# A change to a kernel

A Trainium2 kernel in Tile for eight cores. Each change is traced through the code before it is run; then its result is given, and at the end why.

## The inputs

From the reference program:

~~~python
kernel_name = 'mk_macaron_d1_jaxref_r8_f08bbd'
~~~

The reference program's inputs, by name, type and shape, before any split over the cores:

~~~text
L0_attn_x: bfloat16 [16, 256, 256]
L0_attn_Wq: bfloat16 [2048, 256]
L0_attn_Wk: bfloat16 [512, 256]
L0_attn_Wv: bfloat16 [512, 256]
L0_attn_Wo: bfloat16 [256, 2048]
L0_attn_qn_w: bfloat16 [128]
L0_attn_kn_w: bfloat16 [128]
L0_ffn_gate_w: bfloat16 [256, 768]
L0_ffn_up_w: bfloat16 [256, 768]
L0_ffn_down_w: bfloat16 [768, 256]
L0_ffn_gate_scale: bfloat16 [768]
L0_ffn_up_scale: bfloat16 [768]
L0_ffn_down_scale: bfloat16 [256]
~~~

## The kernel

This version passes the check below. Parts that the changes do not touch are left out, as marked.

~~~python
import numpy as np
import ml_dtypes
import concourse.bass as bass
import concourse.tile as tile
from concourse import mybir
BF = mybir.dt.bfloat16
F32 = mybir.dt.float32
ALU = mybir.AluOpType
ACT = mybir.ActivationFunctionType
PSUM = bass.MemoryType.PSUM
D = 256
T = 256
HD = 128
NH = 16
NKV = 4
I = 768
# ... lines 17 to 21 left out
def _tables():
    inv = 1.0 / 10000.0 ** (np.arange(0, HD, 2, dtype=np.float32) / HD)
    fr = np.arange(T, dtype=np.float32)[:, None] * inv[None, :]
    emb = np.concatenate([fr, fr], axis=-1)
    cs = np.stack([np.cos(emb).T, np.sin(emb).T], axis=1)
    ident = np.eye(HD, dtype=np.float32)
    rot = np.zeros((HD, HD), np.float32)
    for e in range(64):
        rot[e + 64, e] = -1.0
        rot[e, e + 64] = 1.0
    p = np.arange(128)[:, None]
    q = np.arange(64)[None, :]
    m = ((p >= q) & (p <= q + 64)).astype(np.float32)
    m0 = (p <= q).astype(np.float32)
    mask = np.stack([m0, m, m, m], axis=1)
    neg = np.ascontiguousarray((mask.transpose(2, 1, 0) - 1.0) * 1e30)
    b = ml_dtypes.bfloat16
    return (cs.astype(np.float32), np.stack([ident, rot, -rot], axis=1).astype(b), mask.astype(b), neg.astype(b))
def kernel(tc, ins, outs):
    nc = tc.nc
    V, S, G, PE, SP = nc.vector, nc.scalar, nc.gpsimd, nc.tensor, nc.sync
    x, Wq, Wk, Wv, Wo = (ins["L0_attn_" + n] for n in ("x", "Wq", "Wk", "Wv", "Wo"))
    out = outs[0]
    csn, cmn, mkn, ngn = _tables()
    cs_d = nc.inline_tensor(csn, name="cs_tab")
    cm_d = nc.inline_tensor(cmn, name="cm_tab")
    mk_d = nc.inline_tensor(mkn, name="mk_tab")
    ng_d = nc.inline_tensor(ngn, name="ng_tab")
    from contextlib import ExitStack
    es = ExitStack()
    with es:
        cp = es.enter_context(tc.tile_pool(name="const", bufs=1))
        wp = es.enter_context(tc.tile_pool(name="wts", bufs=1))
        tp = es.enter_context(tc.tile_pool(name="tmp", bufs=2))
        pp = es.enter_context(tc.tile_pool(name="ps", bufs=5, space=PSUM))
        ET = mybir.EngineType
        es.enter_context(tc.manual_schedule(engines={ET.PE, ET.Activation, ET.DVE, ET.Pool, ET.SP}))
        def mm_bank(shape, dt=F32):
            return pp.tile(shape, dt, name="mm")
        xt = cp.tile([128, 4, D], BF, name="xt")
        xsrc = x.rearrange("b (t p) d -> b p t d", p=128)
        cm = cp.tile([128, 3, 128], BF, name="cm")
        ident = cm[:, 0, :]
        gu = wp.tile([128, 2, 2, 2, 384], BF, name="gu", tag="rx2")
        gsrc = ins["L0_ffn_gate_w"].rearrange("(k p) (f i) -> f p k i", p=128, f=2)
        usrc = ins["L0_ffn_up_w"].rearrange("(k p) (f i) -> f p k i", p=128, f=2)
        dw = wp.tile([128, NIT, D], BF, name="dw")
        wqn = wp.tile([128, 24, D], BF, name="wqn", tag="rx0")
        won = wp.tile([128, 2, NH * HD], BF, name="won", tag="rx1")
        wqs = Wq.rearrange("(t p) d -> p t d", p=128)
        SP.dma_start(out=xt[:, 0:2], in_=xsrc[0])
        S.dma_start(out=cm[:], in_=cm_d[:])
        SP.dma_start(out=gu[:, 0, 0], in_=gsrc[0])
        S.dma_start(out=gu[:, 0, 1], in_=usrc[0])
        SP.dma_start(out=xt[:, 2:4], in_=xsrc[1])
        S.dma_start(out=gu[:, 1, 0], in_=gsrc[1])
        SP.dma_start(out=gu[:, 1, 1], in_=usrc[1])
        S.dma_start(out=wqn[:, 16:20], in_=Wk.rearrange("(t p) d -> p t d", p=128))
        SP.dma_start(out=dw[:], in_=ins["L0_ffn_down_w"].rearrange("(t p) d -> p t d", p=128))
        S.dma_start(out=wqn[:, 20:24], in_=Wv.rearrange("(t p) d -> p t d", p=128))
        for i in range(4):
            (SP if i % 2 else S).dma_start(out=wqn[:, 4 * i:4 * i + 4], in_=wqs[:, 4 * i:4 * i + 4])
        for t in range(2):
            SP.dma_start(out=won[:, t], in_=Wo.rearrange("(t p) d -> t p d", p=128)[t])
        sml = cp.tile([128, 14], BF, name="sml")
        with nc.allow_non_contiguous_dma(reason="small"):
            G.dma_start(out=sml[:, 0:6], in_=ins["L0_ffn_gate_scale"].rearrange("(t p) -> p t", p=128))
            G.dma_start(out=sml[:, 6:12], in_=ins["L0_ffn_up_scale"].rearrange("(t p) -> p t", p=128))
            G.dma_start(out=sml[:, 12:13], in_=ins["L0_attn_qn_w"].rearrange("(p o) -> p o", o=1))
            G.dma_start(out=sml[:, 13:14], in_=ins["L0_attn_kn_w"].rearrange("(p o) -> p o", o=1))
        mhalf = cp.tile([128, 4], F32, name="mhalf")
        G.memset(mhalf[:], -0.5)
        eps_rms = cp.tile([128, 1], F32, name="eps_rms")
        V.memset(eps_rms[:], RMS_EPS)
        ones = cp.tile([128, 32], BF, name="ones")
        V.memset(ones[:], 1.0)
        def copy(eng, dst, src):
            if eng is S:
                S.copy(dst, src)
            else:
                eng.tensor_copy(out=dst, in_=src)
        class LN:
            def __init__(self, src, tts, dstT, off):
                self.src, self.tts, self.dstT, self.off = src, tts, dstT, off
                n = len(tts)
                self.mv = tp.tile([128, n, 2], F32, name="mv", bufs=3)
                self.ve = tp.tile([128, n], F32, name="ve", bufs=3)
                self.rs = tp.tile([128, n], F32, name="rs", bufs=3)
            def stats(self, j):
                st = tp.tile([128, 6], F32, name="st", bufs=4)
                V.bn_stats(out=st[:], in_=self.src[:, self.tts[j]])
                V.bn_aggr(out=self.mv[:, j], in_=st[:])
            def rstd(self):
                V.tensor_scalar(out=self.ve[:], in0=self.mv[:, :, 1], scalar1=LN_EPS, scalar2=None, op0=ALU.add)
                G.tensor_tensor(out=self.rs[:], in0=self.ve[:], in1=mhalf[:, 0:len(self.tts)], op=ALU.pow)
            def norm(self, again=False):
                if not again:
                    self.xn = [tp.tile([128, D], BF, name="xn", bufs=6) for _ in self.tts]
# ... lines 120 to 135 stand in the diff
        def quant_gu(f):
            src = gu[:, f].rearrange("p i k c -> p (i k c)")
            dst = guq[:, f].rearrange("p i k c -> p (i k c)")
            c = quant_c(src, 1536)
            t = tp.tile([128, 1536], BF, name="qt", bufs=2)
            V.tensor_tensor(out=t[:], in0=src, in1=c[:], op=ALU.add)
            G.tensor_tensor(out=dst[:, 768:], in0=t[:, 768:], in1=c[:, 768:], op=ALU.subtract)
            V.tensor_tensor(out=dst[:, 0:768], in0=t[:, 0:768], in1=c[:, 0:768], op=ALU.subtract)
        wqT = wp.tile([128, 2, 24, 128], BF, name="wqT")
        def transpose_w(t4, eng):
            ps = mm_bank([128, 2, 4, 128], BF)
            for k in range(2):
                for i in range(4):
                    PE.transpose(ps[:, k, i], wqn[:, t4 * 4 + i, k * 128:(k + 1) * 128], ident)
            copy(eng, wqT[:, :, t4 * 4:t4 * 4 + 4], ps[:])
        woT = wp.tile([128, NH, D], BF, name="woT")
        def transpose_wo(h4, eng):
            ps = mm_bank([128, 4, 2, 128], BF)
            for hh in range(4):
                for t in range(2):
                    PE.transpose(ps[:, hh, t], won[:, t, (4 * h4 + hh) * 128:(4 * h4 + hh + 1) * 128], ident)
            copy(eng, woT[:, 4 * h4:4 * h4 + 4], ps[:].rearrange("p h t c -> p h (t c)"))
        class FFN:
            def __init__(self, srcT, res, dst):
# ... lines 160 to 173 stand in the diff
            def down_mm(self, j):
                self.po[j] = po = pp.tile([128, D], F32, name="o", bufs=3)
                for it in range(NIT):
                    PE.matmul(po[:], self.fT[:, it, j * 128:(j + 1) * 128], dwq[:, it], start=it == 0, stop=it == NIT - 1)
            def down_add(self, j):
                V.tensor_tensor(out=self.dst[j], in0=self.po[j][:], in1=self.res[:, j], op=ALU.add)
        xnT1 = cp.tile([128, 2, 512], BF, name="xnT1")
        l0 = LN(xt, (0, 1), xnT1, 0)
        l1 = LN(xt, (2, 3), xnT1, 256)
        S.preload_act_table_set("silu_and_others")
        l0.stats(0)
        l0.stats(1)
        l0.rstd()
        quant_gu(0)
        l0.norm()
        l0.transpose(S)
# ... lines 190 to 198 stand in the diff
        dsb = cp.tile([128, D], BF, name="dsb")
        G.dma_start(out=dsb[:], in_=ins["L0_ffn_down_scale"][:].partition_broadcast(128))
        cs = cp.tile([128, 2, T], F32, name="cs")
        G.dma_start(out=cs[:], in_=cs_d[:])
        mask = cp.tile([128, 4, 64], BF, name="mask")
        G.dma_start(out=mask[:], in_=mk_d[:])
        dq0 = wp.tile([128, NIT * D], BF, name="dq0", tag="rx3")
        dsh = cp.tile([128, D], BF, name="dsh")
        dwq = wp.tile([128, NIT, D], BF, name="dwq")
        dwf = dw[:].rearrange("p a d -> p (a d)")
        dc = quant_c(dwf, NIT * D)
        dt = tp.tile([128, NIT * D], BF, name="qt", bufs=2)
        x1 = cp.tile([128, 4, D], F32, name="x1")
        x2 = cp.tile([128, 4, D], F32, name="x2")
        f0 = FFN(xnT1[:, :, 0:256], xt[:, 0:2], [x1[:, j] for j in (0, 1)])
        f1 = FFN(xnT1[:, :, 256:512], xt[:, 2:4], [x1[:, j] for j in (2, 3)])
        transpose_w(4, S)
        for it in range(3):
            f0.gate_up(it)
        G.tensor_tensor(out=dt[:, 768:], in0=dwf[:, 768:], in1=dc[:, 768:], op=ALU.add)
        G.tensor_tensor(out=dq0[:, 768:], in0=dt[:, 768:], in1=dc[:, 768:], op=ALU.subtract)
        V.tensor_tensor(out=dt[:, 0:768], in0=dwf[:, 0:768], in1=dc[:, 0:768], op=ALU.add)
        V.tensor_tensor(out=dq0[:, 0:768], in0=dt[:, 0:768], in1=dc[:, 0:768], op=ALU.subtract)
        l1.transpose(S)
        for it in range(3, 6):
            f0.gate_up(it)
        transpose_w(5, S)
        V.tensor_scalar(out=dsh[:], in0=dsb[:], scalar1=0.5, scalar2=None, op0=ALU.mult)
        V.tensor_tensor(out=dwq[:], in0=dq0[:].rearrange("p (a d) -> p a d", d=D), in1=dsh[:].unsqueeze(1).to_broadcast([128, NIT, D]), op=ALU.mult)
        for it in range(3):
            f1.gate_up(it)
        f0.down(0)
        xTs, khs, vts, cTs = [], [], [], []
        KEY0 = (0, 0, 64, 128)
        VT = (0, 0, 1, 2)
        for b in range(2):
            khs.append(cp.tile([128, 2, 4, T], BF, name="kh%d" % b))
            xTs.append(cp.tile([128, 2, T], BF, name="xT%d" % b))
            vts.append(cp.tile([128, 3, 512], BF, name="vt%d" % b))
            cTs.append(cp.tile([128, NH, T], BF, name="cT%d" % b))
        w1 = cp.tile([128, 2], F32, name="w1")
        V.tensor_scalar(out=w1[:, 0:1], in0=smf[:, 12:13], scalar1=1.0, scalar2=None, op0=ALU.add)
# ... lines 241 to 265 stand in the diff
            G.memset(sel[32 * h:32 * h + 32, h], 1.0 / 32)
        def pe_broadcast(r, n):
            out = []
            for h2 in range(2):
                ps = mm_bank([128, 2, n])
                for hh in range(2):
                    PE.matmul(ps[:, hh], sel[:, 2 * h2 + hh], r[:], start=True, stop=True)
                out.append(ps)
            return out
        esum = cp.tile([128, 8, 2], F32, name="esum")
        rsum = cp.tile([128, 8], F32, name="rsum")
        tiny = cp.tile([128, 1], F32, name="tiny")
        G.memset(tiny[:], 2.0 ** -62)
        flag = cp.tile([1, 1], mybir.dt.int32, name="flag")
        class Bundle:
            def __init__(self, b, g):
                self.b, self.g = b, g
# ... lines 283 to 324 stand in the diff
                    PE.matmul(ps[:, 0], ident, mk[:, 0, g], start=True, stop=False)
# ... lines 326 to 337 stand in the diff
                        j = 2 * j2 + jj
                        for i in range(2):
# ... lines 340 to 375 stand in the diff
            V.scalar_tensor_tensor(out=dst, in0=rsum[:], scalar=2.0 ** 38, in1=esum[:, :, 0], op0=ALU.is_le, op1=ALU.mult)
        def raise_flag(ok):
            ps = pp.tile([32, 8, 8], F32, name="o", bufs=3)
            PE.matmul(ps[:], ones[:], ok, start=True, stop=True)
            cnt = tp.tile([1, 1], F32, name="cnt", bufs=1)
# ... lines 381 to 394 stand in the diff
                        for i in range(2):
                            PE.matmul(ps[:, j], u.m[:, i, h, 64 * j:64 * j + 64], khs[b][:, i, g, KEY0[j]:KEY0[j] + 128], start=i == 0, stop=i == 1)
                    sm = tp.tile([64, 4, 128], F32, name="sm", tag="qt", bufs=2)
                    V.tensor_tensor(out=sm[:], in0=ps[:], in1=neg[:], op=ALU.add)
                    mx = tp.tile([64, 4], F32, name="mx")
                    V.tensor_reduce(out=mx[:], in_=sm[:], axis=mybir.AxisListType.X, op=ALU.max)
                    V.tensor_tensor(out=sm[:], in0=sm[:], in1=mx[:].unsqueeze(2).to_broadcast([64, 4, 128]), op=ALU.subtract)
                    S.activation(out=sm[:], in_=sm[:], func=ACT.Exp)
# ... lines 403 to 409 stand in the diff
                        PE.transpose(pT[:, j], pb[:, j], cm[0:64, 0, 0:64])
                    S.copy(pt[:, :, h], pT[:])
                for j2 in range(2):
                    ps = mm_bank([128, 2, 4, 64])
                    for jj in range(2):
                        j = 2 * j2 + jj
                        PE.matmul(ps[:, jj], vts[b][:, VT[j], g * 128:(g + 1) * 128], pt[:, j], start=True, stop=True)
# ... lines 417 to 483 stand in the diff
        osrc = out.rearrange("(r b) (t p) d -> b t p r d", b=2, p=128)
        every = [wp.tile([128, 8, D + NOK[i]], BF, name="every%d" % i, tag="rx%d" % i) for i in range(4)]
        def gather(cc, i):
            cc.remote_dma_broadcast_einops(every[i][:], xo[i][:], remote_sem=cc.sems[i], repeat="R p f -> S p R f")
        def store(cc, i):
# ... lines 489 to 536 stand in the diff
                g.down(1)
            with collective() as cc:
                for i in range(4):
                    gather(cc, i)
                for i in range(4):
                    store(cc, i)
~~~

## The check

Each version is built for the chip and then run in the instruction-level simulator with its race detector on. The run must end, and the outputs must be finite and agree with the reference within bounds. A version can fail by a data race, a semaphore race, a deadlock, NaN or inf, wrong values, a read of memory that it has not written, or a refusal by the build. The simulator fills memory that was never written with NaN and refuses most reads of bytes that still belong to an earlier tile. Tile gives a tile its slot at its first write; tiles of one tag take their slots in the order in which the code first writes them, while other ready work may be reordered; a deadlock over slots is found when the kernel is built.

## Change 1, to the kernel above

~~~diff
--- before.py
+++ after.py
@@ -120,16 +120,22 @@
                 for tt, j, xn in zip(self.tts, range(2), self.xn):
                     V.tensor_scalar(out=xn[:], in0=self.src[:, tt], scalar1=self.mv[:, j, 0:1], scalar2=self.rs[:, j:j + 1], op0=ALU.subtract, op1=ALU.mult)
             def transpose(self, eng):
-                ps = mm_bank([128, 2, 2, 128], BF)
-                for j in range(2):
+                self.transpose_mm()
+                self.transpose_copy(eng)
+            def transpose_mm(self):
+                n = len(self.tts)
+                self.ps = ps = mm_bank([128, 2, n, 128], BF)
+                for j in range(n):
                     for k in range(2):
                         PE.transpose(ps[:, k, j], self.xn[j][:, k * 128:(k + 1) * 128], ident)
-                copy(eng, self.dstT[:, :, self.off:self.off + 256].rearrange("p k (j t) -> p k j t", j=2), ps[:])
+            def transpose_copy(self, eng):
+                n = len(self.tts)
+                copy(eng, self.dstT[:, :, self.off:self.off + 128 * n].rearrange("p k (j t) -> p k j t", j=n), self.ps[:])
         U16 = mybir.dt.uint16
         def quant_c(src, n):
-            e = tp.tile([128, n], BF, name="qe", bufs=1)
+            e = tp.tile([128, n], BF, name="qe", tag="m", bufs=3)
             V.tensor_scalar(out=e[:].bitcast(U16), in0=src.bitcast(U16), scalar1=0x7F80, scalar2=None, op0=ALU.bitwise_and)
-            c = tp.tile([128, n], BF, name="qc", bufs=2)
+            c = tp.tile([128, n], BF, name="qc", tag="m", bufs=3)
             V.tensor_scalar(out=c[:], in0=e[:], scalar1=2.0 ** -6, scalar2=24.0, op0=ALU.max, op1=ALU.mult)
             return c
         guq = wp.tile([128, 2, 2, 2, 384], BF, name="guq")
@@ -160,14 +166,15 @@
                 self.srcT, self.res, self.dst = srcT, res, dst
                 self.fT = tp.tile([128, NIT, T], BF, name="fT")
                 self.po = [None, None]
-            def gate_up(self, it):
-                ps = mm_bank([128, 2, T])
+            def gate_up(self, it, j=None):
+                n, lo = (T, 0) if j is None else (128, 128 * j)
+                ps = mm_bank([128, 2, n])
                 for i in range(2):
                     for k in range(2):
-                        PE.matmul(ps[:, i], guq[:, it // 3, i, k, (it % 3) * 128:(it % 3 + 1) * 128], self.srcT[:, k], start=k == 0, stop=k == 1)
-                sg = tp.tile([128, T], BF, name="sg", bufs=3)
+                        PE.matmul(ps[:, i], guq[:, it // 3, i, k, (it % 3) * 128:(it % 3 + 1) * 128], self.srcT[:, k, lo:lo + n], start=k == 0, stop=k == 1)
+                sg = tp.tile([128, n], BF, name="sg%d" % n, bufs=4)
                 S.activation(out=sg[:], in_=ps[:, 0], func=ACT.Silu, scale=gs[:, it:it + 1])
-                V.scalar_tensor_tensor(out=self.fT[:, it], in0=ps[:, 1], scalar=us[:, it:it + 1], in1=sg[:], op0=ALU.mult, op1=ALU.mult)
+                V.scalar_tensor_tensor(out=self.fT[:, it, lo:lo + n], in0=ps[:, 1], scalar=us[:, it:it + 1], in1=sg[:], op0=ALU.mult, op1=ALU.mult)
             def down(self, j):
                 self.down_mm(j)
                 self.down_add(j)
@@ -190,9 +197,9 @@
         l1.stats(0)
         l1.stats(1)
         l1.rstd()
-        quant_gu(1)
         smf = cp.tile([128, 14], F32, name="smf")
         V.tensor_copy(out=smf[:], in_=sml[:])
+        quant_gu(1)
         gs = smf[:, 0:6]
         us = smf[:, 6:12]
         l1.norm()
@@ -241,25 +248,29 @@
         V.tensor_scalar(out=w1[:, 1:2], in0=smf[:, 13:14], scalar1=1.0, scalar2=HD ** -0.5, op0=ALU.add, op1=ALU.mult)
         tabs = cp.tile([128, 2, 2, T], BF, name="tabs")
         l2 = [LN(x1, (2 * b, 2 * b + 1), xTs[b], 0) for b in range(2)]
+        l2[0].stats(0)
         f0.down(1)
-        l2[0].stats(0)
         l2[0].stats(1)
         l2[0].rstd()
         for i in (1, 0):
             G.tensor_scalar(out=tabs[:, i], in0=cs[:], scalar1=w1[:, i:i + 1], scalar2=None, op0=ALU.mult)
         l2[0].norm()
-        for it in range(3, 6):
-            f1.gate_up(it)
+        f1.gate_up(3)
+        f1.gate_up(4)
+        l2[0].transpose_mm()
+        f1.gate_up(5)
         transpose_w(0, S)
-        l2[0].transpose(V)
+        l2[0].transpose_copy(V)
         S.preload_act_table_set("natural_log_exp_and_others")
-        dp = es.enter_context(tc.tile_pool(name="dram", bufs=4, space=bass.MemoryType.DRAM))
-        def row_broadcast(dst, r, n):
+        dp = es.enter_context(tc.tile_pool(name="dram", bufs=12, space=bass.MemoryType.DRAM))
+        def to_dram(r, n):
             d = dp.tile([4, n], BF, name="rd")
             SP.dma_start(out=d[:], in_=r[0:128:32])
+            return d
+        def from_dram(dst, d):
             SP.dma_start(out=dst, in_=d[:].rearrange("h t -> (h t)").partition_broadcast(128))
-        FAST_B = (0, 1, 2, 3, 8, 9)
-        FAST_E = (8, 9)
+        FAST_B = ()
+        FAST_E = ()
         sel = cp.tile([128, 4, 128], BF, name="sel")
         G.memset(sel[:], 0.0)
         for h in range(4):
@@ -283,42 +294,48 @@
                 self.i = 5 * b + (0 if g is None else g + 1)
                 self.wcols = 16 if g is None else 4 * g
                 self.tab = 1 if g is None else 0
-            def A(self):
+                self.fast_b = self.i in FAST_B
+            def A(self, engs=(S, S)):
                 xT = xTs[self.b]
-                self.qb = qb = tp.tile([128, 4, T], BF, name="qb", bufs=5)
-                self.sq = sq = tp.tile([128, 4, T], BF, name="sq", bufs=3)
+                self.qb = qb = tp.tile([128, 4, T], BF, name="qb", bufs=6)
                 for h2 in range(2):
                     ps = mm_bank([128, 2, T])
                     for hh in range(2):
                         for k in range(2):
                             PE.matmul(ps[:, hh], wqT[:, k, self.wcols + 2 * h2 + hh], xT[:, k, 0:T], start=k == 0, stop=k == 1)
-                    S.copy(qb[:, 2 * h2:2 * h2 + 2], ps[:])
-                    (V if self.i in FAST_B else G).tensor_tensor(out=sq[:, 2 * h2:2 * h2 + 2], in0=qb[:, 2 * h2:2 * h2 + 2], in1=qb[:, 2 * h2:2 * h2 + 2], op=ALU.mult)
+                    copy(engs[h2], qb[:, 2 * h2:2 * h2 + 2], ps[:])
+            def square(self, engs=(V, V)):
+                self.sq = sq = tp.tile([128, 4, T], BF, name="sq", bufs=4)
+                for h2 in range(2):
+                    h = slice(2 * h2, 2 * h2 + 2)
+                    engs[h2].tensor_tensor(out=sq[:, h], in0=self.qb[:, h], in1=self.qb[:, h], op=ALU.mult)
             def B(self):
                 ss = pp.tile([128, T], F32, name="o", bufs=3)
                 for h in range(4):
                     PE.matmul(ss[32 * h:32 * h + 32], ones[:], self.sq[:, h], start=True, stop=True, tile_position=(0, 32 * h))
-                ln = tp.tile([128, T], F32, name="ln", bufs=3)
-                r = tp.tile([128, T], BF, name="r", bufs=4)
+                ln = tp.tile([128, T], F32, name="ln", bufs=2)
+                self.r = r = tp.tile([128, T], BF, name="r", bufs=8)
                 S.activation(out=ln[:], in_=ss[:], func=ACT.Ln, scale=1.0 / HD, bias=eps_rms[:])
                 S.activation(out=r[:], in_=ln[:], func=ACT.Exp, scale=-0.5)
-                self.rb = rb = tp.tile([128, 4, T], BF, name="rb", bufs=4)
-                self.r = r
-                if self.i not in FAST_B:
-                    row_broadcast(rb[:].rearrange("p h t -> p (h t)"), r, T)
-            def R(self):
-                self.rb = pe_broadcast(self.r, T)
+                if not self.fast_b:
+                    self.rd = to_dram(r, T)
+            def H(self):
+                if self.fast_b:
+                    self.rb = pe_broadcast(self.r, T)
+                else:
+                    self.rb = tp.tile([128, 4, T], BF, name="rb", bufs=5)
+                    from_dram(self.rb[:].rearrange("p h t -> p (h t)"), self.rd)
             def C(self):
                 qb = self.qb
-                if self.i in FAST_B:
+                if self.fast_b:
                     for h2 in range(2):
                         V.tensor_tensor(out=qb[:, 2 * h2:2 * h2 + 2], in0=qb[:, 2 * h2:2 * h2 + 2], in1=self.rb[h2][:], op=ALU.mult)
                 else:
                     V.tensor_tensor(out=qb[:], in0=qb[:], in1=self.rb[:], op=ALU.mult)
-                self.m = m = tp.tile([128, 2, 4, T], BF, name="m", bufs=3)
+                self.m = m = tp.tile([128, 2, 4, T], BF, name="m", tag="m", bufs=3)
                 V.tensor_tensor(out=m[:], in0=qb[:].unsqueeze(1).to_broadcast([128, 2, 4, T]),
                                 in1=tabs[:, self.tab].unsqueeze(2).to_broadcast([128, 2, 4, T]), op=ALU.mult)
-            def KH(self):
+            def K(self, engs):
                 kh, mk = khs[self.b], self.m
                 for g in range(4):
                     ps = mm_bank([128, 2, T])
@@ -326,12 +343,10 @@
                     PE.matmul(ps[:, 0], cm[:, 1], mk[:, 1, g], start=False, stop=True)
                     PE.matmul(ps[:, 1], ident, mk[:, 1, g], start=True, stop=False)
                     PE.matmul(ps[:, 1], cm[:, 2], mk[:, 0, g], start=False, stop=True)
-                    copy(S, kh[:, :, g], ps[:])
+                    copy(engs[g], kh[:, :, g], ps[:])
             def D(self):
-                if self.g is None:
-                    return self.KH()
                 g, mq, kh = self.g, self.m, khs[self.b]
-                self.pt = pt = tp.tile([128, 4, 4, 64], BF, name="pt", bufs=4)
+                self.pt = pt = tp.tile([128, 4, 4, 64], BF, name="pt", bufs=6)
                 for j2 in range(2):
                     ps = mm_bank([128, 2, 4, 64])
                     for jj in range(2):
@@ -340,36 +355,36 @@
                             PE.matmul(ps[:, jj], kh[:, i, g, KEY0[j]:KEY0[j] + 128], mq[:, i, :, 64 * j:64 * j + 64], start=i == 0, stop=i == 1)
                     S.activation(out=pt[:, 2 * j2:2 * j2 + 2], in_=ps[:], func=ACT.Exp,
                                  accum_out=esum[:, 4 * self.b + g, j2:j2 + 1])
-                    (V if j2 and self.i < 7 else G).tensor_tensor(out=pt[:, 2 * j2:2 * j2 + 2], in0=pt[:, 2 * j2:2 * j2 + 2],
-                                    in1=mask[:, 2 * j2:2 * j2 + 2].unsqueeze(2).to_broadcast([128, 2, 4, 64]), op=ALU.mult)
+            def M(self, engs):
+                for j2 in range(2):
+                    p = self.pt[:, 2 * j2:2 * j2 + 2]
+                    engs[j2].tensor_tensor(out=p, in0=p, in1=mask[:, 2 * j2:2 * j2 + 2].unsqueeze(2).to_broadcast([128, 2, 4, 64]), op=ALU.mult)
             def E(self):
-                if self.g is None:
-                    return
                 pl = pp.tile([128, 256], F32, name="o", bufs=3)
                 for j in range(4):
                     PE.matmul(pl[32 * j:32 * j + 32], ones[:], self.pt[:, j].rearrange("p h q -> p (h q)"), start=True, stop=True, tile_position=(0, 32 * j))
-                ll = tp.tile([128, 256], F32, name="ln", bufs=3)
+                ll = tp.tile([128, 256], F32, name="ln", bufs=2)
                 S.activation(out=ll[:], in_=pl[:], func=ACT.Ln, bias=tiny[:])
-                rl = tp.tile([128, 256], BF, name="r", bufs=4)
+                self.rl = rl = tp.tile([128, 256], BF, name="r", bufs=8)
                 k = 4 * self.b + self.g
                 S.activation(out=rl[:], in_=ll[:], func=ACT.Exp, scale=-1.0, accum_out=rsum[:, k:k + 1])
-                self.rlb = rlb = tp.tile([128, 4, 256], BF, name="rlb", bufs=3)
+                if self.i not in FAST_E:
+                    self.rld = to_dram(rl, 256)
+            def G(self):
+                self.rlb = rlb = tp.tile([128, 4, 256], BF, name="rlb", bufs=5)
                 if self.i in FAST_E:
-                    for j2, ps in enumerate(pe_broadcast(rl, 256)):
+                    for j2, ps in enumerate(pe_broadcast(self.rl, 256)):
                         copy(S, rlb[:, 2 * j2:2 * j2 + 2], ps[:])
                 else:
-                    row_broadcast(rlb[:].rearrange("p h t -> p (h t)"), rl, 256)
-            def F(self):
-                if self.g is None:
-                    return
+                    from_dram(rlb[:].rearrange("p h t -> p (h t)"), self.rld)
+            def F(self, j2):
                 g = self.g
-                for j2 in range(2):
-                    ps = mm_bank([128, 2, 4, 64])
-                    for jj in range(2):
-                        j = 2 * j2 + jj
-                        PE.matmul(ps[:, jj], vts[self.b][:, VT[j], g * 128:(g + 1) * 128], self.pt[:, j], start=True, stop=True)
-                    V.tensor_tensor(out=cTs[self.b][:, 4 * g:4 * g + 4, 128 * j2:128 * j2 + 128].rearrange("p h (j q) -> p j h q", j=2),
-                                    in0=ps[:], in1=self.rlb[:, 2 * j2:2 * j2 + 2].rearrange("p j (h q) -> p j h q", h=4), op=ALU.mult)
+                ps = mm_bank([128, 2, 4, 64])
+                for jj in range(2):
+                    j = 2 * j2 + jj
+                    PE.matmul(ps[:, jj], vts[self.b][:, VT[j], g * 128:(g + 1) * 128], self.pt[:, j], start=True, stop=True)
+                V.tensor_tensor(out=cTs[self.b][:, 4 * g:4 * g + 4, 128 * j2:128 * j2 + 128].rearrange("p h (j q) -> p j h q", j=2),
+                                in0=ps[:], in1=self.rlb[:, 2 * j2:2 * j2 + 2].rearrange("p j (h q) -> p j h q", h=4), op=ALU.mult)
         def check_sums(dst):
             V.tensor_scalar(out=esum[:], in0=esum[:], scalar1=2.0 ** 60, scalar2=None, op0=ALU.is_le)
             V.tensor_tensor(out=esum[:, :, 0], in0=esum[:, :, 0], in1=esum[:, :, 1], op=ALU.mult)
@@ -381,14 +396,14 @@
             V.tensor_reduce(out=cnt[:], in_=ps[0:1].rearrange("p a b -> p (a b)"), axis=mybir.AxisListType.X, op=ALU.min)
             V.tensor_scalar(out=flag[:], in0=cnt[:], scalar1=127.5, scalar2=None, op0=ALU.is_lt)
         def robust_attention(b):
-            neg = tp.tile([64, 4, 128], BF, name="neg", tag="qe", bufs=1)
+            neg = tp.tile([64, 4, 128], BF, name="neg", bufs=1)
             SP.dma_start(out=neg[:], in_=ng_d[:])
             for g in range(4):
                 u = Bundle(b, g)
-                u.i = FAST_B[0]
-                for st in "ABRC":
+                u.fast_b = True
+                for st in "A square B H C".split():
                     getattr(u, st)()
-                pt = tp.tile([128, 4, 4, 64], BF, name="pt", bufs=4)
+                pt = tp.tile([128, 4, 4, 64], BF, name="pt", bufs=6)
                 for h in range(4):
                     ps = mm_bank([64, 4, 128])
                     for j in range(4):
@@ -403,7 +418,7 @@
                     sl = tp.tile([64, 4], F32, name="sl")
                     V.tensor_reduce(out=sl[:], in_=sm[:], axis=mybir.AxisListType.X, op=ALU.add)
                     V.reciprocal(out=sl[:], in_=sl[:])
-                    pb = tp.tile([64, 4, 128], BF, name="pb", tag="qc", bufs=2)
+                    pb = tp.tile([64, 4, 128], BF, name="pb", tag="rb", bufs=5)
                     V.tensor_tensor(out=pb[:], in0=sm[:], in1=sl[:].unsqueeze(2).to_broadcast([64, 4, 128]), op=ALU.mult)
                     pT = mm_bank([128, 4, 64], BF)
                     for j in range(4):
@@ -417,67 +432,30 @@
                     S.copy(cTs[b][:, 4 * g:4 * g + 4, 128 * j2:128 * j2 + 128].rearrange("p h (j q) -> p j h q", j=2), ps[:])
             for j in range(2):
                 wo(b, j)
-        def values(b):
+        def values(b, engs):
             for j in range(3):
                 ps = mm_bank([128, 512])
                 for k in range(2):
                     PE.matmul(ps[:], xTs[b][:, k, 64 * j:64 * j + 128], wqT[:, k, 20:24].rearrange("p a c -> p (a c)"), start=k == 0, stop=k == 1)
-                copy(V if j % 2 else S, vts[b][:, j], ps[:])
+                copy(engs[j], vts[b][:, j], ps[:])
+        wops = {}
+        def wo_mm(b, j, g):
+            tt = 2 * b + j
+            if g == 0:
+                wops[tt] = pp.tile([128, D], F32, name="o", bufs=3)
+            for h in range(4 * g, 4 * g + 4):
+                PE.matmul(wops[tt][:], cTs[b][:, h, j * 128:(j + 1) * 128], woT[:, h], start=h == 0, stop=h == NH - 1)
+        def wo_add(b, j):
+            tt = 2 * b + j
+            V.tensor_tensor(out=x2[:, tt], in0=wops[tt][:], in1=x1[:, tt], op=ALU.add)
         def wo(b, j):
-            tt = 2 * b + j
-            po = pp.tile([128, D], F32, name="o", bufs=3)
-            for h in range(NH):
-                PE.matmul(po[:], cTs[b][:, h, j * 128:(j + 1) * 128], woT[:, h], start=h == 0, stop=h == NH - 1)
-            V.tensor_tensor(out=x2[:, tt], in0=po[:], in1=x1[:, tt], op=ALU.add)
+            for g in range(4):
+                wo_mm(b, j, g)
+            wo_add(b, j)
         us_ = [Bundle(b, g) for b in range(2) for g in (None, 0, 1, 2, 3)]
-        def do(stage, i):
-            if 0 <= i < 10:
-                getattr(us_[i], stage)()
         xnT3 = [cp.tile([128, 2, T], BF, name="xnT3%d" % b) for b in range(2)]
-        l3 = [LN(x2, (2 * b, 2 * b + 1), xnT3[b], 0) for b in range(2)]
-        def f1_down():
-            for j in range(2):
-                f1.down_add(j)
-                l2[1].stats(j)
-            l2[1].rstd()
-        def wo0(j):
-            wo(0, j)
-            l3[0].stats(j)
-            if j:
-                l3[0].rstd()
-        extra = {
-            "fm": lambda: (f1.down_mm(0), f1.down_mm(1)),
-            "fd": f1_down,
-            "l2n": l2[1].norm,
-            "l2t": lambda: l2[1].transpose(S),
-            "v0": lambda: values(0),
-            "v1": lambda: values(1),
-            "w1": lambda: transpose_w(1, V),
-            "w2": lambda: transpose_w(2, V),
-            "w3": lambda: transpose_w(3, V),
-            "o0": lambda: (transpose_wo(0, V), transpose_wo(1, S)),
-            "o1": lambda: (transpose_wo(2, V), transpose_wo(3, V)),
-            "wo0": lambda: wo0(0),
-            "wo1": lambda: wo0(1),
-            "l3n": l3[0].norm,
-            "l3t": lambda: l3[0].transpose(V),
-        }
-        order = """
-            A0 A1 B0 fm R0 C0 B1 R1 w1 C1 fd v0 l2n A2 D0 B2 l2t w2 R2 A3 C2 D1 B3 w3 R3
-            A4 E1 o0 C3 D2 B4
-            A5 o1 E2 D3 B5
-            A6 F1 C4 E3 B6 D4 v1
-            A7 F2 C5 E4 D5 B7
-            A8 F3 C6 B8 D6
-            A9 R8 F4 C7 E6 D7 B9 C8 wo0 R9
-            D8 E7 wo1 C9 F6 D9 E8 l3n F7 E9 l3t
-        """
-        for tok in order.split():
-            if tok in extra:
-                extra[tok]()
-            else:
-                do(tok[0], int(tok[1:]))
-        NOK = (0, 8, 0, 0)
+        l3 = [LN(x2, (tt,), xnT3[tt // 2], tt % 2 * 128) for tt in range(4)]
+        NOK = (0, 0, 8, 0)
         xo = [cp.tile([128, D + NOK[i]], BF, name="xo%d" % i) for i in range(4)]
         g0 = FFN(xnT3[0], x2[:, 0:2], [xo[j][:, 0:D] for j in (0, 1)])
         g1 = FFN(xnT3[1], x2[:, 2:4], [xo[j][:, 0:D] for j in (2, 3)])
@@ -489,48 +467,95 @@
             cc.wait_inc(cc.sems[i], 16, acquire=[every[i][:]])
             SP.dma_start(out=osrc[i // 2, i % 2], in_=every[i][:, :, 0:D])
         collective = lambda: tc.collective(replica_groups=[list(range(8))], shared_outs=[e[:] for e in every], sems=4)
+        def token(k, n, o):
+            if k == "A":
+                us_[n].A(o)
+            elif k == "S":
+                us_[n].square(o)
+            elif k == "K":
+                us_[5 * n].K(o)
+            elif k == "V":
+                values(n, o)
+            elif k == "M":
+                us_[n].M(o)
+            elif k in "BHCDEG":
+                getattr(us_[n], k)()
+            elif k in "Ff":
+                us_[n].F("Ff".index(k))
+            elif k == "w":
+                transpose_w(n, o[0])
+            elif k == "o":
+                transpose_wo(n, o[0])
+            elif k == "x":
+                f1.down_mm(n)
+            elif k == "y":
+                f1.down_add(n)
+                l2[1].stats(n)
+                if n:
+                    l2[1].rstd()
+            elif k == "l":
+                l2[1].norm()
+            elif k == "t":
+                l2[1].transpose(o[0])
+            elif k == "W":
+                tt, g = n // 4, n % 4
+                wo_mm(tt // 2, tt % 2, g)
+                if g == 3:
+                    wo_add(tt // 2, tt % 2)
+                    l3[tt].stats(0)
+                    l3[tt].rstd()
+            elif k == "N":
+                l3[n].norm()
+            elif k == "T":
+                l3[n].transpose(o[0])
+            elif k == "Z":
+                S.preload_act_table_set("silu_and_others")
+            elif k == "q":
+                g0.gate_up(n)
+            elif k == "g":
+                g1.gate_up(n % 6, n // 6)
+        order = """
+            w1:S A0:VS x0 S0:VV A1:SS y0 B0 x1 H0 S1:VV w3:S y1 A2:VS B1 H1 S2:VG A4:VS w2:S S4:VG l o0:V o2:V B2
+            t:V C0 A3:SS H2 S3:GV B4 A5:SS H4 S5:GG A6:VS B3 C1 K0:SSSV B5 D1 H3 S6:GG H5 C2 A7:VS M1:GV B6 S7:GG
+            C4 H6 A8:SV E1 D2 o1:V B7 M2:GV A9:VS D4 V0:SSS G1 C3 H7 S8:GG D3 B8 S9:GG C5 E2 H8 C6 M3:GG K1:VSVS
+            M4:GG B9 C7 G2 D6 H9 E3 o3:V f1 E4 C8 G3 D7 M6:GG G4 V1:SSS F1 f2 M7:GG C9 E6 D8 G6 F2 f3 f4 E7 W4 W5
+            D9 M8:GG F4 F3 W6 M9:GV E8 G7 W7 F6 E9 f6 W0 N1 W1 W2 G8 W3 f7 F7 N0 Z W12 f8 T1:S W8 F8 G9 W13 F9
+            T0:S W9 f9 q4 W10 W11 W14 W15 q0 q1 q3 q2 q5 N2 N3 d0 T2:S T3:V d1 g11 g6 g3 g4 g0 g2 g1 g5 g8 g7 g10
+            g9 d2 d3
+        """
+        toks = [(t[0], t[1:].split(":")) for t in order.split()]
+        toks = [(k, int(a[0] or 0), [{"S": S, "V": V, "G": G}[e] for e in (a[1] if len(a) > 1 else "")]) for k, a in toks]
+        first = [k for k, _, _ in toks].index("d")
+        for t in toks[:first]:
+            token(*t)
         with collective() as cc:
-            S.preload_act_table_set("silu_and_others")
-            check_sums(xo[1][:, D:D + 8])
-            us_[8].F()
-            us_[9].F()
-            g0.gate_up(0)
-            wo(1, 0)
-            g0.gate_up(1)
-            l3[1].stats(0)
-            wo(1, 1)
-            l3[1].stats(1)
-            l3[1].rstd()
-            for it in range(2, 6):
-                g0.gate_up(it)
-            l3[1].norm()
-            g0.down(0)
-            l3[1].transpose(V)
-            g0.down(1)
-            gather(cc, 0)
-            gather(cc, 1)
-            store(cc, 0)
-            store(cc, 1)
-            for it in range(6):
-                g1.gate_up(it)
-            for j in range(2):
-                g1.down(j)
-                gather(cc, 2 + j)
-            store(cc, 2)
-            raise_flag(every[1][:, :, D:D + 8])
-            store(cc, 3)
+            last = None
+            for k, n, o in toks[first:]:
+                if k != "d":
+                    token(k, n, o)
+                    continue
+                if n == 2:
+                    check_sums(xo[2][:, D:D + 8])
+                (g0 if n < 2 else g1).down(n % 2)
+                gather(cc, n)
+                if last is not None:
+                    store(cc, last)
+                last = n
+            raise_flag(every[2][:, :, D:D + 8])
+            store(cc, last)
         bad = nc.values_load(flag[0:1, 0:1], min_val=0, max_val=1)
         with tc.If(bad > 0, preferred_fallthrough_block=False):
             S.preload_act_table_set("natural_log_exp_and_others")
             for b in range(2):
                 robust_attention(b)
-                for j in range(2):
-                    l3[b].stats(j)
-                l3[b].rstd()
-                l3[b].norm(True)
+                for ln in l3[2 * b:2 * b + 2]:
+                    ln.stats(0)
+                    ln.rstd()
+                    ln.norm(True)
             S.preload_act_table_set("silu_and_others")
             for b, g in enumerate((g0, g1)):
-                l3[b].transpose(V)
+                for ln in l3[2 * b:2 * b + 2]:
+                    ln.transpose(V)
                 for it in range(6):
                     g.gate_up(it)
                 g.down(0)
~~~

### Trace

1. Diff in order.
- `LN.transpose` splits into `transpose_mm`/`transpose_copy`, sized by `n = len(self.tts)`; one "mm" bank.
- `quant_c`: `e` and `c` move to tag "m", bufs=3, shared with `Bundle.m`.
- `gate_up` gains `j`; sg tags become "sg256"/"sg128", bufs=4.
- `quant_gu(1)` moves behind the `smf` copy; `l2[0]` transposes move among f1's gate_ups.
- `row_broadcast` becomes `to_dram`/`from_dram`, DRAM bufs=12; FAST_B and FAST_E are empty.
- `Bundle`: stages A, S, B, H, C, K, D, M, E, G, F; bufs of qb 6, sq 4, ln 2, r 8, rb 5, pt 6, rlb 5.
- `robust_attention`: `neg` gets its own slot, `pb` takes tag "rb".
- `wo` splits into `wo_mm`/`wo_add`; `l3` goes from two LN objects of two tiles each to four of one tile each; NOK moves to index 2.
- The schedule becomes a token string; the If block loops over `l3[2 * b:2 * b + 2]`.

2. Transpose split. With n=1, `ps` is [128,2,1,128] and the destination is `off:off+128`; offsets `tt % 2 * 128` are 0 and 128, so T0 and T1 fill xnT3[0], and T2 and T3 fill xnT3[1]. With n=2 the width is 256 as before. The shapes agree.

3. Do quant tiles block tag "m"? First writes run e0 slot 0, c0 slot 1, e1 slot 2, c1 slot 0 (e0 is consumed making c0), e2 slot 1 (c0 is last read in `quant_gu(0)`'s subtracts), c2 slot 2. C0 then takes the slot of c1, whose readers are already issued. Later m tiles run C0, C1, C2, C4, C3: K0 precedes C4 and D1 precedes C3. Every release needs only earlier tokens.

4. Space in SBUF, bytes per partition, small tiles padded to 32.
- const: 57024, including cT 16384, kh 8192, vt 6144, x1 and x2 8192, and xo 2080.
- wts: rx2 6144 + dw 3072 + rx0 12288 + rx1 8192 + guq 6144 + wqT 12288 + woT 8192 + rx3 4096 + dwq 3072 = 63488.
- tmp: qb 12288 + sq 8192 + ln 2048 + r 4096 + rb 10240 + m 12288 + pt 12288 + rlb 10240 = 71680; xn 3072, qt 6144, fT 6144, sg 3072, neg 1024 give 91136; mv, ve, rs, st, cnt, mx, sl add 576, so 91712.

The total is 212224. The Trainium skill's page on SBUF gives about 208 KiB usable, which is about 212,800. It fits by about 600 bytes, a thin margin.

5. PSUM: "mm" bufs=5 and "o" bufs=3 make eight banks. Do open wops hold "o" too long? W4 opens tt 1 and W7 closes it; E8 falls between and holds one more, E9 another, so three at most. W0 to W3 then open and close tt 0, W12 opens tt 3, W8 opens tt 2, and the downs follow after closure. x0 and x1 are closed by y0 and y1. Three banks suffice.

6. Is the DRAM round trip ordered? `to_dram` writes `d` and `from_dram` reads the same tile, so Tile's dependency tracking orders the two SP transfers. In the robust path `u.fast_b = True`, so B skips `to_dram` and H uses `pe_broadcast`; `self.rd` is never needed there. pb in tag "rb" is [64,4,128] bf16, 1024 bytes inside 2048.

7. Other slots: A6 is the seventh qb after A0, A1, A2, A4, A3, A5, and needs A0's tile, released by C0, which precedes A3. D8 is the seventh pt and needs D1's, released by f1 and F1, both earlier. These queues drain.

8. Now the four LN objects. The unchanged constructor writes `self.mv = tp.tile([128, n, 2], F32, name="mv", bufs=3)`, and likewise `ve` and `rs` with bufs=3. `tile()` is called once per object, so each object keeps one mv tile for its whole life. The first write is `V.bn_aggr(out=self.mv[:, j], in_=st[:])`.

9. First writes of mv in code order: l0, l1, l2[0], l2[1], then l3 in the order that tokens finish `wo`. W7 gives tt 1, W3 gives tt 0, W15 and W11 give the last two. The string has `W12 ... W13 ... W9 ... W10 W11 W14 W15`, so W11 (tt 2) comes before W15 (tt 3). Slots: l0 0, l1 1, l2[0] 2, l2[1] 0, l3[1] 1, l3[0] 2, l3[2] 0 after l2[1]'s `norm`, and l3[3] needs a fourth live slot unless some l3 tile is finished.

10. Are the earlier l3 tiles finished at N0 and N1? The If block calls, for every `ln in l3[2 * b:2 * b + 2]`, `ln.stats(0)`, `ln.rstd()`, `ln.norm(True)`. These write and read the same `self.mv`, `self.ve` and `self.rs` objects; nothing creates new ones. `norm(True)` only keeps `self.xn`. A tile's release depends on all its accessors, so l3[1], l3[0] and l3[2] keep their mv slots into the If.

11. Can l3[3] proceed? Token W15 runs `l3[tt].stats(0)`, whose `bn_aggr` is l3[3].mv's first write and waits for one of three slots held until the If. The If follows that write in code on the manually scheduled Vector queue, and it also needs `flag`, from `raise_flag(every[2][:, :, D:D + 8])`, after the gather of 2. That gather follows `g1.down(0)`, which reads fT made from xnT3[1], which needs T3, N3 and so l3[3]'s statistics. The circle closes. `ve` and `rs` form the same one.

12. Why did the earlier form escape? It had only `l3[0]` and `l3[1]` alive into the If, two tiles against three slots. Tile xn has six slots and four l3 tiles, and fT has two for g0 and g1, so neither adds a circle.

13. Remaining places: NOK index 2 makes every2 8*264*2 = 4224 bytes, below rx2's 6144; `check_sums(xo[2][:, D:D + 8])` is written before `gather(cc, 2)`, and `raise_flag` reads columns that the gather fills, after `store(cc, 2)`'s wait. G engine operands are SBUF in S, M and the memsets; PSUM copies go to S or V. No other fault appears.

14. Forecast: the slot circle on mv, with four l3 statistics tiles held to the If against three slots, holds on every schedule and should be found when the kernel is built. The space margin of about 600 bytes is the lesser risk, and would be a refusal instead.

Verdict before the run: it deadlocks (chance of passing: 5 in 100).

### Result

The version deadlocked.

~~~text
concourse.bass_interp.DeadlockException: Deadlock detected!
Tile mv_435 (needed by I-1342, InstBNStatsAggregate from kernel.py::113) is waiting for a slot of tag 'mv' (without tag= or offset=, a tile's tag is its name) of pool 'tmp' (bufs=3); all of that tag's slots are held by mv_426, mv_429, mv_432.
Tile sg256_1382 (needed by I-1383, InstActivation from kernel.py::176) is waiting for a slot of tag 'sg256' (without tag= or offset=, a tile's tag is its name) of pool 'tmp' (bufs=4); all of that tag's slots are held by sg256_1350, sg256_1358, sg256_1366, sg256_1374.
If the tiles on a line above must be live at the same time, raise bufs= for their tag or give some of them another tag.
Core 0, ins I-1343, InstTensorScalarPtr from kernel.py::115 deadlocked waiting for instruction I-1342, InstBNStatsAggregate from kernel.py::113 to complete in instruction I-1343
Core 0, ins I-1344, InstTensorTensor from kernel.py::116 deadlocked waiting for instruction I-1343, InstTensorScalarPtr from kernel.py::115 to complete in instruction I-1344
Core 0, ins I-1352, InstTensorScalarPtr from kernel.py::177 deadlocked waiting for instruction I-1343, InstTensorScalarPtr from kernel.py::115 to start in instruction I-1352
Core 0, ins I-1360, InstTensorScalarPtr from kernel.py::177 deadlocked waiting for instruction I-1352, InstTensorScalarPtr from kernel.py::177 to start in instruction I-1360
Core 0, ins I-1368, InstTensorScalarPtr from kernel.py::177 deadlocked waiting for instruction I-1360, InstTensorScalarPtr from kernel.py::177 to start in instruction I-1368
Core 0, ins I-1384, InstTensorScalarPtr from kernel.py::177 deadlocked waiting for instruction I-1383, InstActivation from kernel.py::176 to complete in instruction I-1384
Core 0, ins I-1386, InstTensorScalarPtr from kernel.py::121 deadlocked waiting for instruction I-1384, InstTensorScalarPtr from kernel.py::177 to start in instruction I-1386
Core 0, ins I-1388, InstTensorSc
~~~

## Trying a fix

Steps 9 to 11 found this fault: `mv_435` is the fourth `l3` tile, and `mv_426`, `mv_429` and `mv_432` are the three held for the If. The `sg256_1382` line follows from the stalled Vector queue. Tags `mv`, `ve` and `rs` each need four slots.

~~~diff
--- before.py
+++ after.py
@@ -105,7 +105,7 @@
                 self.src, self.tts, self.dstT, self.off = src, tts, dstT, off
                 n = len(tts)
-                self.mv = tp.tile([128, n, 2], F32, name="mv", bufs=3)
-                self.ve = tp.tile([128, n], F32, name="ve", bufs=3)
-                self.rs = tp.tile([128, n], F32, name="rs", bufs=3)
+                self.mv = tp.tile([128, n, 2], F32, name="mv", bufs=4)
+                self.ve = tp.tile([128, n], F32, name="ve", bufs=4)
+                self.rs = tp.tile([128, n], F32, name="rs", bufs=4)
             def stats(self, j):
                 st = tp.tile([128, 6], F32, name="st", bufs=4)
~~~

The four tiles of `l0`, `l1` and `l2` finish before the four of `l3` need their slots, so four slots per tag let `W15` write its statistics and the queues behind it drain. The three extra slots cost 96 bytes, taking the total of step 4 from 212224 to 212320, about 500 below the usable space of about 212,800. The `xn` and `fT` tiles fit. What remains is a space total resting on partly left-out lines, or a fault hidden in the tail or the If. Chance of passing: 85 in 100.

The patched version passed the check.

The run confirms that four slots each for `mv`, `ve` and `rs` let the build finish and the results pass; on a chip the patched version was not run. It cures the fault and gives up no part of the change, at 96 bytes per partition. The roughly 500 bytes left over are a reckoning, not a reading. No run raised one tag alone, so the need for `ve` and `rs` rests on the code.

## Why change 1 failed

The rule is Tile's: a tile's slot is released only after all its accessors, and those of an `l3` statistics tile include the calls in the If. Nothing before that block can take its slot.

The circle closes on the Vector queue. The If needs `flag`; the add of `g1.down(0)` before `gather(cc, 2)` and the reduce in `raise_flag` are Vector instructions written after the blocked `bn_aggr`, so they cannot run first.

Before the change only two `l3` objects lived into the If, against three slots, and that surplus protected these lines.

On a chip. The build stops while the instructions are being ordered, so no program exists and nothing reaches a chip.

The trace in hindsight. Steps 8 to 11 decided it. One link of step 11 is false: `g1.down(0)` reads columns 0 to 127 of fT, which come from T2 and `l3[2]`, while T3 fills the other half of `xnT3[1]`; the circle closes by the order of the Vector queue, which step 11 also names. In step 5, E9 does not fall between W4 and W7 but after W7; three banks still suffice. The space doubt of step 4 did not come true: the patched version, at 212320 by the same count, passed. Step 4 rests on NIT = 6, whose definition is left out but agrees with `for it in range(6)`. The trace did not foresee the sg256 line, a knock-on: the queued products of q0, q1, q3 and q2 never read their four tiles, so q5 finds no slot.

To carry over. When a change makes more tiles of one tag that later code, such as an If block, still touches, count how many are live at once from first write to last use and compare with `bufs` of their tag. If there are more tiles than slots, ask whether a last use that would free a slot can run before the first write that waits for it; here none could.
